# A change to a kernel

A Trainium2 kernel in raw Bass. Each change is traced through the code before it is run; then its result is given, and at the end why.

## The inputs

From the reference program:

~~~python
kernel_name = 'mk_sandwich_d1_jaxref_r4_cb061b'
_drawn_inputs = setup_inputs
def setup_inputs(seed: int=0):
    np.random.seed(seed)
    _w = jnp.asarray
    def _L0_attn_setup():
        import jax, jax.numpy as jnp
        import numpy as np
        import math
        DIM = 256
        HEADS = 16
        HEAD_DIM = DIM // HEADS
        B, N = (1, 1024)
        key = jax.random.key(seed)
        k1, k2, k3, k4 = jax.random.split(key, 4)
        content = jax.random.normal(k1, (B, N, DIM), dtype=jnp.float32)
        Wq = jnp.eye(DIM, dtype=jnp.float32) + 0.02 * jax.random.normal(k2, (DIM, DIM), dtype=jnp.float32)
        Wk = jnp.eye(DIM, dtype=jnp.float32) + 0.02 * jax.random.normal(k3, (DIM, DIM), dtype=jnp.float32)
        Wv = jnp.eye(DIM, dtype=jnp.float32) + 0.02 * jax.random.normal(k4, (DIM, DIM), dtype=jnp.float32)
        return {'content': content, 'Wq': Wq, 'Wk': Wk, 'Wv': Wv}
    _L0_attn_in = _L0_attn_setup()
    def _L0_ffn_setup():
        import jax, jax.numpy as jnp
        import numpy as np
        B, S, D = (4, 512, 256)
        E, K = (8, 2)
        DFF = 4 * D
        key = jax.random.key(seed)
        k1, k2, k3, k4 = jax.random.split(key, 4)
        x = jax.random.normal(k1, (B, S, D), dtype=jnp.float32)
        router_w = jax.random.normal(k2, (D, E), dtype=jnp.float32) * (1.0 / np.sqrt(D))
        w_fc = jax.random.normal(k3, (E, D, DFF), dtype=jnp.float32) * (1.0 / np.sqrt(D))
        w_proj = jax.random.normal(k4, (E, DFF, D), dtype=jnp.float32) * (1.0 / np.sqrt(DFF))
        return {'x': x, 'router_w': router_w, 'w_fc': w_fc, 'w_proj': w_proj}
    _L0_ffn_in = _L0_ffn_setup()
    _d = {'L0_attn_content': _L0_attn_in['content'], 'L0_attn_Wq': _L0_attn_in['Wq'], 'L0_attn_Wk': _L0_attn_in['Wk'], 'L0_attn_Wv': _L0_attn_in['Wv'], 'L0_ffn_router_w': _L0_ffn_in['router_w'], 'L0_ffn_w_fc': _L0_ffn_in['w_fc'], 'L0_ffn_w_proj': _L0_ffn_in['w_proj']}
    _x0 = _d['L0_attn_content']
    _d['L0_attn_content'] = jax.random.normal(jax.random.fold_in(jax.random.key(seed), 1), (4, 1024, 256), dtype=_x0.dtype)
    del _x0
    return _d
def setup_inputs(seed=0):
    import zlib
    import numpy as np
    out = dict(_drawn_inputs(seed))
    spreads = {}
    factors = {}
    for name, (base, spread) in spreads.items():
        noise = np.random.default_rng([zlib.crc32(name.encode()), seed]).standard_normal(out[name].shape)
        drawn = base * np.exp(spread * noise) if base else spread * noise
        out[name] = jnp.asarray(drawn.astype(out[name].dtype))
    for name, factor in factors.items():
        out[name] = (out[name] * factor).astype(out[name].dtype)
    return out
~~~

## The kernel

This version passes the check below. Parts that the changes do not touch are left out, as marked.

~~~python
import concourse.bass as bass
from concourse import mybir
from contextlib import ExitStack
def sandwich(nc, x_d, wq_d, wk_d, wv_d, router_d, wfc_d, wproj_d, out_d):
    F32, BF16, I32, U32 = mybir.dt.float32, mybir.dt.bfloat16, mybir.dt.int32, mybir.dt.uint32
    ACT = mybir.ActivationFunctionType
    ALU = mybir.AluOpType
    AX = mybir.AxisListType
    ds = bass.ds
    P = 128
    NB, N, D = x_d.shape
    H, DH = 16, D // 16
    KC = D // P
    QT = N // P
    NH = NB * H
    TT = NB * QT
    E, _, FF = wfc_d.shape
# ... lines 18 to 24 stand in the diff
    TERMS = 6
    SROWS = TERMS * DH
    Q_SCALE = DH ** -0.5
    EPS = 1e-5
# ... lines 29 to 38 stand in the diff
            return ctx.enter_context(nc.sbuf_tensor(name, shape, dt))
        def sem(name):
            return ctx.enter_context(nc.semaphore(name))
        wfc = sb("wfc", [P, E * WSTEP])
        arena = sb("arena", [P, E * WSTEP])
        yx = sb("yx", [P, TT, D])
        x1 = sb("x1", [P, TT, D])
        KB = 256
        GH = 4
# ... lines 48 to 50 left out
        v_sb = arena[:, 0:NH * QT * DH]
        a0 = NH * QT * DH
        slots = [arena[:, a0:a0 + 2 * GQK], arena[:, a0 + 2 * GQK:a0 + 4 * GQK], wfc[:, 6 * WSTEP:8 * WSTEP]]
# ... lines 54 to 59 stand in the diff
                 for s in range(NET)]
        w0 += NET * GH * 512
        md_sb = [wfc[:, w0 + s * GH * P:w0 + (s + 1) * GH * P].rearrange("p (h q) -> p h q", h=GH) for s in range(NET)]
        w0 += NET * GH * P
        vh = [wfc[:, w0 + s * GH * QT * VW:w0 + (s + 1) * GH * QT * VW].rearrange("p (h i d) -> p h i d", h=GH, d=VW)
# ... lines 65 to 85 left out
        stats = sb("stats", [P, 2, TPC, 6])
        mv = sb("mv", [P, 2, TPC, 2])
        std = sb("std", [P, 2, TPC])
        rstd = sb("rstd", [P, 2, TPC])
# ... lines 90 to 102 left out
        pause = sb("pause", [P, 1])
# ... lines 104 to 106 left out
        rt = sb("rt", [P, N])
        TE = TPC * E
# ... lines 109 to 118 stand in the diff
        gtmp = sb("gtmp", [P, TT])
        iota_e = sb("iota_e", [P, E])
        lower = sb("lower", [P, P], BF16)
        ones = sb("ones", [P, P], BF16)
        thr = sb("thr", [P, TT])
        cnt = sb("cnt", [P, E])
        ntile = sb("ntile", [P, E])
        tle = sb("tle", [P, E, E])
        endt = sb("endt", [P, E])
# ... lines 128 to 142 stand in the diff
        tmp_e = sb("tmp_e", [P, E, E])
        x2T_f = x2T[:, :, :].rearrange("p k t -> p (k t)")
# ... lines 145 to 151 stand in the diff
            nonlocal o
            o += n
            return ym[:, o - n:o]
        xslot = [piece(D) for _ in range(2)]
        yslot = [piece(D) for _ in range(2)]
# ... lines 157 to 163 stand in the diff
        s_w = sem("s_w")
        s_ident = sem("s_ident")
        s_const = sem("s_const")
# ... lines 167 to 192 left out
        s_ST = sem("s_ST")
# ... lines 194 to 197 left out
        s_poc = sem("s_poc")
        s_T4 = sem("s_T4")
# ... lines 200 to 207 stand in the diff
        s_vary = sem("s_vary")
        s_rsy = sem("s_rsy")
# ... lines 210 to 214 left out
        s_x2 = sem("s_x2")
# ... lines 216 to 220 left out
        s_ex2 = sem("s_ex2")
        s_oh = sem("s_oh")
# ... lines 223 to 232 stand in the diff
        s_fc = sem("s_fc")
# ... lines 234 to 236 left out
        s_hed = sem("s_hed")
# ... lines 238 to 250 stand in the diff
        NGR = NH // GH
        MROW = 96
        MR = 3 * QT
        assert SROWS == MROW and N == 1024 and NGR == 16 and QT == 8
        HQ = QT // 2
        HALVES = (1, 0)
        BURSTS = tuple((i, 1) for i in range(QT)) + tuple((i, 0) for i in range(HQ))
        NBU = len(BURSTS)
        NCH = (NBU + HQ) * GH
        LAG_M, LAG_E, LAG_B = 9, 10, 9
        NPC = 1
# ... lines 262 to 310 left out
        G = TT // TPC
        LN_STEP, TAIL_END = 8, 49
        at_stats = [LN_STEP * g + 1 for g in range(G)]
# ... lines 314 to 316 left out
        at_turn_x = [x + LN_STEP + 6 for x in at_stats]
# ... lines 318 to 324 stand in the diff
            if not isinstance(p, int) or p < NGR:
# ... lines 326 to 333 stand in the diff
            eng.wait_ge(s, v)
        def groups(eng, body):
            for p in range(NSL):
                body(p, p)
            with eng.Fori(0, (NGR - 1 - NSL) // NSL) as r:
# ... lines 339 to 353 left out
        def _(sp):
# ... lines 355 to 398 left out
            with sp.Fori(0, (NGR - 1 - NSL) // NSL) as r:
                for u in range(NSL):
                    sp.wait_ge(s_ST, NCH * (NSL * r + (u + 1)))
                    load_group(NSL * r + (NSL + u), u)
            sp.wait_ge(s_ST, NCH * (NGR - NSL))
            load_group(NGR - 1, (NGR - 1) % NSL)
            def load_wproj(e):
                sp.dma_start(arena[:, e * WSTEP:(e + 1) * WSTEP].rearrange("p (c d) -> p c d", c=FC),
# ... lines 407 to 469 stand in the diff
            pool.memset(dmask[:, :], 0.0).then_inc(s_const, 1)
            pool.memset(zero8[:, :], 0.0).then_inc(s_const, 1)
            for u in range(NSL):
                pool.memset(vh[u], 1.0).then_inc(s_const, 1)
            pool.wait_ge(s_const, 8 + NSL)
            for u in range(NSL):
                pool.memset(ks[u][MROW:MROW + MR], 1.0).then_inc(s_const, 1)
            pool.wait_ge(s_const, 8 + 2 * NSL)
# ... lines 478 to 492 stand in the diff
                               base=0, pattern=[[-1, P]], channel_multiplier=1).then_inc(s_ident, 1)
            pool.affine_select(out=lower[:, :], in_=lower[:, :], compare_op=ALU.is_gt, fill=0.0,
                               base=0, pattern=[[1, P]], channel_multiplier=-1).then_inc(s_const, 1)
            pool.affine_select(out=causal[:, :], in_=causal[:, :], compare_op=ALU.is_ge, fill=0.0, base=0,
                               pattern=[[1, P]], channel_multiplier=-1).then_inc(s_const, 1)
            pool.affine_select(out=identb[:, :], in_=identb[:, :], compare_op=ALU.not_equal, fill=1.0,
                               base=0, pattern=[[-1, P]], channel_multiplier=1).then_inc(s_const, 1)
            for part in range(3):
                if part:
                    pool.wait_ge(s_const, NCONST - 3 + part)
                pool.affine_select(out=dmask[:, :], in_=dmask[:, :], compare_op=ALU.not_equal, fill=1.0,
                                   base=-MROW - QT * part, pattern=[[-1, QT]],
                                   channel_multiplier=1).then_inc(s_const, 1)
            pool.affine_select(out=tle[:, :, :], in_=tle[:, :, :], compare_op=ALU.is_ge, fill=0.0,
                               base=0, pattern=[[1, E], [-1, E]], channel_multiplier=0).then_inc(s_const, 1)
# ... lines 508 to 516 left out
            pool.wait_ge(s_const, NCONST)
            def add_x1(g):
# ... lines 519 to 521 left out
                pool.tensor_tensor(x1[:, g * TPC:(g + 1) * TPC, :], x1[:, g * TPC:(g + 1) * TPC, :],
# ... lines 523 to 543 stand in the diff
                        if not live(p, back):
# ... lines 545 to 549 left out
                        pool.tensor_tensor(parts_[:, 0, :], nm, zero8[:, :], ALU.add).then_inc(s_sp, 1)
                        pool.wait_ge(s_sp, 4 * h + 1)
                        pool.tensor_tensor(mres[:, s, :], nm, parts_[:, 0, :], ALU.subtract).then_inc(s_sp, 1)
# ... lines 553 to 574 left out
                    for b, back in due(at_mask, k):
# ... lines 576 to 578 left out
                        pool.wait_ge(s_expB, NCH * g + (chunk_of(b, GH - 1) + 1))
                        wait_pos(pool, s_pv, NBU * g + b - NET + 1)
                        q = upper(b) - P
                        pool.tensor_tensor(md_sb[b % NET], et_sb[b % NET][:, :, q:q + P], causal[:, :].unsqueeze(1).to_broadcast([P, GH, P]),
                                           ALU.mult).then_inc(s_mask, 1)
                        pool.wait_ge(s_mask, NDG * g + sum(diagonal(x) for x in range(b + 1)))
                    for g in tail(at_rs, p, k):
# ... lines 586 to 616 stand in the diff
            nc.scalar.activation(warm[:, 0:1], cst0[:, 0:1], ACT.Sqrt).then_inc(s_warm, 1)
            def root_c(n, s):
                act.wait_ge(s_var, n + 1)
                nc.scalar.activation(std[:, s, :], mv[:, s, :, 1], ACT.Sqrt).then_inc(s_std, 1)
            def copy_xn(n, s):
                act.wait_ge(s_xt, KC * n + 1)
                wait_pos(act, s_v, 2 * (n - 1))
                nc.scalar.copy(xnT[s][:, 0, :], bk(0)).then_inc(s_xta, 1)
# ... lines 625 to 651 left out
            def body(p, u):
                for k in range(U):
# ... lines 654 to 663 left out
                    for c, back in due(at_chunk, k):
# ... lines 665 to 668 left out
                        if is_corner(c):
# ... lines 670 to 672 left out
                            nc.scalar.activation(bk(ebank(c)), bk(ebank(c)), ACT.Exp,
                                                 accum_out=den_u[:, (u - back) % NSL, hl, i:i + 1]).then_inc(s_expB, 1)
                            continue
                        b, hl = divmod(3 * (c // 4) + c % 4, GH)
                        wait_pos(act, s_pv, NBU * g + b - NET + 1)
                        nc.scalar.activation(et_sb[b % NET][:, hl, :], bk(ebank(c)), ACT.Exp).then_inc(s_expB, 1)
# ... lines 679 to 684 stand in the diff
            nc.scalar.activation(warm[:, 1:2], cst0[:, 0:1], ACT.Gelu).then_inc(s_warm, 1)
            def mix(t):
                for hf in range(2):
                    act.wait_ge(s_fc, 2 * t + hf + 1)
                    wait_pos(act, s_ht, 2 * t)
                    nc.scalar.activation(hid[:, hf * 512:(hf + 1) * 512], bk(1 + hf), ACT.Gelu).then_inc(s_ge, 1)
                act.wait_ge(s_ht, 2 * t + 1)
                wait_pos(act, s_pr, t)
                nc.scalar.copy(hidT[:, 0:4, :], bk(3).rearrange("p (c t) -> p c t", c=4)).then_inc(s_hea, 1)
            mix(0)
            with act.Fori(1, NT) as t:
# ... lines 696 to 705 stand in the diff
            pe.wait_ge(s_ident, 1)
# ... lines 707 to 757 left out
            def pieces(p, u, k):
                for n, back in due(at_piece, k):
                    if not live(p, back):
                        continue
                    b, piece = divmod(n, NPC)
# ... lines 763 to 803 left out
            rank = bk(3)[:, 0:(TT + 1) * E].rearrange("p (t e) -> p t e", e=E)
# ... lines 805 to 857 left out
            pe.wait_ge(s_const, NCONST)
            groups(pe, body)
            pe.wait_ge(s_expB, NCH * NGR)
            pe.wait_ge(s_norm, 2 * NGR)
            for g in range(min(in_tail(at_logits), in_tail(at_count) + 1), G):
                if g >= in_tail(at_turn_x):
                    turn_x(g)
                if g >= in_tail(at_logits):
                    logits(g)
# ... lines 867 to 872 stand in the diff
                pe.wait_ge(s_xs[s], 16 * (t // 2 + 1) if isinstance(t, int) else t * 8 + 8 * (2 - s))
                wait_pos(pe, s_me, t)
                for kc in range(KC):
                    ins = nc.tensor.transpose(bk(0)[:, kc * P:(kc + 1) * P], xslot[s][:, kc * P:(kc + 1) * P],
                                              ident[:, :])
                ins.then_inc(s_mt, 1)
# ... lines 879 to 928 left out
        def _(dve):
# ... lines 930 to 996 left out
            rank = bk(3)[:, 0:(TT + 1) * E].rearrange("p (t e) -> p t e", e=E)
            def choose(g):
                tiles, n = ds(g * TPC, TPC), CRT * g
# ... lines 1000 to 1015 left out
                for j in range(TOPK):
                    ins = nc.vector.tensor_tensor(oh[:, j, tiles, :],
                                                  choice[:, :, j].unsqueeze(2).to_broadcast([P, TPC, E]),
                                                  iota_e[:, :].unsqueeze(1).to_broadcast([P, TPC, E]), ALU.is_equal)
                ins.then_inc(s_rt, 1)
                dve.wait_ge(s_rt, n + 5)
                nc.vector.tensor_tensor(oh_bf[:, tiles, :], oh[:, 0, tiles, :], oh[:, 1, tiles, :],
                                        ALU.add).then_inc(s_oh, 1)
# ... lines 1024 to 1041 stand in the diff
                    dve.wait_ge(s_const, NCONST)
                    dve.wait_ge(s_norm, 2 * (NGR - QT // 2))
                if g == G - QT // TPC:
                    dve.wait_ge(s_norm, 2 * NGR)
                if y:
                    ln_bn(rows(yx, g), 0, s_bny)
# ... lines 1048 to 1121 left out
            def link(ins):
                n_r[0] += 1
                ins.then_inc(s_r, 1)
# ... lines 1125 to 1170 stand in the diff
                nc.vector.tensor_copy(xsT[:, :, :], bk(0)[:, 0:KC * P].rearrange("p (k t) -> p k t", k=KC))\
                  .then_inc(s_me, 1)
            def copy_h(t):
                dve.wait_ge(s_ht, 2 * t + 2)
                wait_pos(dve, s_pr, t)
                nc.vector.tensor_copy(hidT[:, 4:8, :], bk(4).rearrange("p (c t) -> p c t", c=4)).then_inc(s_hed, 1)
# ... lines 1177 to 1192 left out
            NL3 = (NT - 4) // 2
            with dve.Fori(0, NL3) as q:
                mix(2 * q + 3, 1)
# ... lines 1196 to 1242 stand in the diff
    import concourse.bacc as _bacc
# ... lines 1244 to 1256 left out
~~~

## The check

Each version is built for the chip and then run in the instruction-level simulator with its race detector on. The run must end, and the outputs must be finite and agree with the reference within bounds. A version can fail by a data race, a semaphore race, a deadlock, NaN or inf, wrong values, a read of memory that it has not written, or a refusal by the build. The simulator fills memory that was never written with NaN and refuses most reads of bytes that still belong to an earlier tile. The race detector takes semaphore waits and drains, with what follows from them, as order. Queue order serves between TensorE's matmuls and transposes, except in the row-tile case below; on another engine it does not order a compute instruction's write after an earlier compute instruction's read, whatever the distance. It also counts as data races, when nothing orders them, two engines on one PSUM bank and 32-partition quadrant, reads included; two matmuls from different row tiles of one tiling mode into one bank and quadrant; and two Pool instructions in which different Q7 cores both read or both write the same 16 partitions, the cores being counted from each operand's start partition. A wait on an engine's compute instruction covers its earlier compute instructions. Most reads of SBUF or PSUM bytes last written under another tensor's name are refused, padding included.

## Change 1, to the kernel above

~~~diff
--- before.py
+++ after.py
@@ -18,7 +18,7 @@
     FC = FF // P
     TOPK = 2
     NT = TT * TOPK + E - 1
-    REG = NB * N + P
+    NTOK = NB * N
     CT = 512
     TPC = CT // P
     CPB = N // CT
@@ -29,10 +29,12 @@
     WSTEP = KC * FF
     assert WSTEP == FC * D and CPB == 2 and N == 1024
     qk_d = nc.dram_tensor("qk_parts", [2, 3, NB * D, N], BF16, kind="Internal").ap()
-    xs_d = nc.dram_tensor("expert_in", [E * REG, D], F32, kind="Internal").ap()
-    ys_d = nc.dram_tensor("expert_out", [NT * P, D], F32, kind="Internal").ap()
+    x2_d = nc.dram_tensor("expert_in", [NTOK, D], F32, kind="Internal").ap()
+    ys_d = nc.dram_tensor("expert_out", [TOPK * NTOK + P, D], F32, kind="Internal").ap()
     x_t = x_d.rearrange("b (i p) d -> p (b i) d", p=P)
     out_t = out_d.rearrange("b (i p) d -> p (b i) d", p=P)
+    x2_t = x2_d.rearrange("(t p) d -> p t d", p=P)
+    ys_t = ys_d[0:TOPK * NTOK, :].rearrange("(j t p) d -> p t j d", j=TOPK, p=P)
     ctx = ExitStack()
     with ctx:
         def sb(name, shape, dt=F32):
@@ -54,6 +56,14 @@
         assert a0 + 4 * GQK <= E * WSTEP and 2 * GQK == 2 * WSTEP
         qs = [sl[:, 0:GQK].bitcast(BF16).rearrange("p (h n) -> p h n", h=GH) for sl in slots]
         ks = [sl[:, GQK:2 * GQK].bitcast(BF16).rearrange("p (h n) -> p h n", h=GH) for sl in slots]
+        NPR = TOPK * TT
+        lo1 = arena[:, 6 * WSTEP:8 * WSTEP].bitcast(BF16).rearrange("p (j t l) -> p j t l", j=TOPK, l=P)
+        lo1_n = arena[:, 6 * WSTEP:8 * WSTEP].bitcast(BF16).rearrange("p (n l) -> p n l", l=P)
+        PCE, HSL = 16, 2
+        HW3 = PCE * 3 * NT // 2
+        hi1 = [arena[:, 4 * WSTEP + s * HW3:4 * WSTEP + (s + 1) * HW3].bitcast(BF16)
+               .rearrange("p (n v c) -> p n v c", v=3, c=NT) for s in range(HSL)]
+        assert NPR * P == 4 * WSTEP and HSL * HW3 <= 2 * WSTEP and NPR % PCE == 0
         NET = 3
         w0 = 0
         et_sb = [wfc[:, w0 + s * GH * 512:w0 + (s + 1) * GH * 512].rearrange("p (h q) -> p h q", h=GH)
@@ -109,10 +119,8 @@
         lg = rt[:, 0:TE].rearrange("p (t e) -> p t e", e=E)
         top = rt[:, TE:TE + TPC * 8].rearrange("p (t e) -> p t e", e=8)
         topi = rt[:, 2 * TE:2 * TE + TPC * 8].bitcast(U32).rearrange("p (t e) -> p t e", e=8)
-        slot_e = rt[:, 3 * TE:4 * TE].rearrange("p (t e) -> p t e", e=E)
         slot_j = rt[:, 4 * TE:6 * TE].rearrange("p (j t e) -> p j t e", j=TOPK, e=E)
         choice = rt[:, 6 * TE:6 * TE + TPC * TOPK].rearrange("p (t j) -> p t j", j=TOPK)
-        zero = rt[:, 256:256 + D]
         oh = rt[:, 512:512 + TOPK * TT * E].rearrange("p (j t e) -> p j t e", j=TOPK, e=E)
         oh_bf = sb("oh_bf", [P, TT, E], BF16)
         gate = sb("gate", [P, TOPK, TT])
@@ -128,15 +136,16 @@
         base = sb("base", [P, E])
         posf = sb("posf", [P, TOPK, TT])
         posd = sb("posd", [P, TOPK, TT])
-        pos_in = sb("pos_in", [P, TOPK, TT], I32)
-        pos = sb("pos", [P, TOPK, TT], I32)
-        region = sb("region", [P, E])
-        padf = sb("padf", [1, E])
-        pad = sb("pad", [1, E], I32)
-        assert 3 * NT <= 256
-        first, valid, rowf = [rt[0:1, i * NT:(i + 1) * NT] for i in range(3)]
-        row = sb("row", [1, NT], I32)
-        iota_t = sb("iota_t", [1, NT])
+        lof = sb("lof", [P, TOPK, TT])
+        iota_l = sb("iota_l", [P, P])
+        loi = sb("loi", [P, 2, TOPK, TPC], I32)
+        iota_c = sb("iota_c", [P, NT])
+        vtab = sb("vtab", [P, TOPK, TT])
+        pcol = sb("pcol", [P, 1])
+        trash = sb("trash", [P, 1])
+        colf = rt[:, 0:TOPK * TT].rearrange("p (j t) -> p j t", j=TOPK)
+        tok, dest = rt[:, 512:512 + NT].bitcast(I32), rt[:, 640:640 + NT].bitcast(I32)
+        df, dpad = rt[:, 256:256 + NT], rt[:, 384:384 + NT]
         tabf = sb("tabf", [1, NT])
         tab = sb("tab", [1, NT], I32)
         x2T = sb("x2T", [P, KC, CT])
@@ -145,7 +154,6 @@
         tmp = x2T_f[:, 0:TOPK * TT * E].rearrange("p (j t e) -> p j t e", j=TOPK, e=E)
         tmp_t = x2T_f[:, TT * E:2 * TT * E].rearrange("p (e t) -> p e t", e=E)
         tmp_n = x2T_f[0:1, 0:NT * E].rearrange("p (t e) -> p t e", e=E)
-        NG = 8
         ym = yx_f if NB == 4 else pa
         o = 0
         def piece(n):
@@ -157,7 +165,8 @@
         hid = piece(FF)
         hidT = piece(FF).rearrange("p (c t) -> p c t", c=FC)
         xsT = piece(KC * P).rearrange("p (k t) -> p k t", k=KC)
-        ct = [piece(2 * D).rearrange("p (j d) -> p j d", j=2) for _ in range(NG)]
+        yv = wfc[:, :].rearrange("p (t j d) -> p t j d", j=TOPK, d=D)
+        negm = sb("negm", [P, 2, TPC])
         ps = ctx.enter_context(nc.psum_tensor("ps", [P, 8, 512], F32))
         def bk(i):
             return ps[:, i, :]
@@ -200,8 +209,6 @@
         s_rc = sem("s_rc")
         s_norm = sem("s_norm")
         s_zero = sem("s_zero")
-        s_xsz = sem("s_xsz")
-        s_pad = sem("s_pad")
         s_xin = sem("s_xin")
         s_wp = sem("s_wp")
         s_bny = sem("s_bny")
@@ -223,10 +230,17 @@
         s_rank = sem("s_rank")
         s_rt = sem("s_rt")
         s_rp = sem("s_rp")
-        s_pos = sem("s_pos")
-        s_pos2 = sem("s_pos2")
+        s_lo = sem("s_lo")
+        s_lo1 = sem("s_lo1")
+        s_x2w = sem("s_x2w")
+        s_hi = sem("s_hi")
+        s_hip = sem("s_hip")
+        s_hiv = sem("s_hiv")
+        s_inv = sem("s_inv")
+        s_tok = sem("s_tok")
+        s_dest = sem("s_dest")
+        s_gate = sem("s_gate")
         s_tab = sem("s_tab")
-        s_sc = sem("s_sc")
         s_xs = [sem("s_xs0"), sem("s_xs1")]
         s_mt = sem("s_mt")
         s_me = sem("s_me")
@@ -238,13 +252,16 @@
         s_pr = sem("s_pr")
         s_yo = sem("s_yo")
         s_ys = [sem("s_ys0"), sem("s_ys1")]
-        s_g = [sem(f"s_g{i}") for i in range(NG)]
+        s_yl = [sem(f"s_yl{i}") for i in range(TT // TPC)]
+        s_ysc = sem("s_ysc")
         s_cf = sem("s_cf")
-        s_cb = sem("s_cb")
         s_var3 = sem("s_var3")
         s_std3 = sem("s_std3")
+        s_rs3 = sem("s_rs3")
+        s_nm = sem("s_nm")
+        s_ap = sem("s_ap")
         s_o = sem("s_o")
-        s_out = [sem(f"s_out{i}") for i in range(NG)]
+        s_out = sem("s_out")
         s_warm = sem("s_warm")
         block = ctx.enter_context(nc.Block())
         U = GH * QT
@@ -318,7 +335,6 @@
         at_copy_x = [x + 1 for x in at_turn_x]
         at_logits = [x + 2 for x in at_turn_x]
         at_count = [x + 2 * LN_STEP + 6 for x in at_stats]
-        at_scatter = [3 * LN_STEP + 6 + n for n in range(G * TPC * TOPK)]
         def in_tail(at):
             return sum(x < TAIL_END for x in at)
         def tail(at, p, k):
@@ -326,8 +342,9 @@
                 return []
             return [n for n, x in enumerate(at[:in_tail(at)]) if x == U * (p - NGR) + k]
         assert in_tail(at_stats) == in_tail(at_apply) and in_tail(at_stats) * TPC <= TT - QT
-        CRT, CRP = 5, 3
+        CRT, CRP = 5, 2
         NCONST = 26
+        NZERO = 5
         def wait_pos(eng, s, v):
             if isinstance(v, int) and v <= 0:
                 return
@@ -407,63 +424,39 @@
                              wproj_d[e].rearrange("(c p) d -> p c d", p=P)).then_inc(s_wp, 16)
             assert (NGR - 3) % NSL == 1 and (NGR - 2) % NSL == 2 and (NGR - 1) % NSL == 0 and a0 == 4 * WSTEP
             sp.wait_ge(s_ST, NCH * (NGR - 2))
-            for e in (6, 7):
-                load_wproj(e)
             sp.wait_ge(s_vc, NGR)
             for e in range(4):
                 load_wproj(e)
             sp.wait_ge(s_ST, NCH * (NGR - 1))
             for c in range(6 * KC, 8 * KC):
                 load_wfc(c)
-            sp.wait_ge(s_ST, NCH * NGR)
-            for e in (4, 5):
-                load_wproj(e)
             sp.wait_ge(s_pv, NBU * NGR)
             for c in range(4 * KC):
                 load_wfc(c)
             sp.wait_ge(s_T4, 2 * NGR)
             for c in range(4 * KC, 6 * KC):
                 load_wfc(c)
-            sp.wait_ge(s_pad, 1)
-            sp.wait_ge(s_zero, 2)
-            with sp.Fori(0, E) as e:
-                at = sp.value_load(pad[0:1, ds(e, 1)], min_val=0, max_val=E * REG - P)
-                sp.dma_start(xs_d[ds(at, P), :], zero).then_inc(s_xsz, 16)
-            def fetch(t, s):
-                at = sp.value_load(row[0:1, ds(t, 1)], min_val=0, max_val=E * REG - P)
-                sp.dma_start(xslot[s], xs_d[ds(at, P), :]).then_inc(s_xs[s], 16)
-            sp.wait_ge(s_tab, 1)
-            sp.wait_ge(s_xsz, 16 * E)
-            sp.wait_ge(s_sc, 16 * TT * TOPK)
+            for g in range(TT // TPC):
+                sp.wait_ge(s_x2, g + 1)
+                sp.dma_start(x2_t[:, g * TPC:(g + 1) * TPC, :], yx[:, g * TPC:(g + 1) * TPC, :]).then_inc(s_x2w, 16)
+            sp.wait_ge(s_inv, NPR // PCE)
+            for e in range(4, E):
+                load_wproj(e)
             for s in range(2):
-                fetch(s, s)
-            def store_tile(t, s):
-                sp.wait_ge(s_yo, t + 1)
-                sp.dma_start(ys_d[ds(t * P, P), :], yslot[s]).then_inc(s_ys[s], 16)
-            def load_tile(t, s):
-                sp.wait_ge(s_mt, t - 1)
-                fetch(t, s)
-            load_tile(2, 0)
-            NL = (NT - 3) // 2
-            with sp.Fori(0, NL) as q:
-                for s in range(2):
-                    load_tile(2 * q + 3 + s, 1 - s)
-                    store_tile(2 * q + s, s)
-            for t in range(2 * NL + 3, NT):
-                load_tile(t, t % 2)
-            for t in range(2 * NL, NT):
-                store_tile(t, t % 2)
-            with sp.Fori(0, TT // NG) as g:
-                for j in range(NG):
-                    sp.wait_ge(s_o, NG * g + j + 1)
-                    sp.dma_start(out_t[:, ds(NG * g + j, 1), :], ct[j][:, 1:2, :]).then_inc(s_out[j], 16)
-            for j in range(NG):
-                sp.wait_ge(s_out[j], 16 * TT // NG)
+                sp.wait_ge(s_ys[s], 16 * ((NT + 1 - s) // 2))
+            for q in range(TT // TPC):
+                for j in range(TOPK):
+                    sp.dma_start(yv[:, q * TPC:(q + 1) * TPC, j, :], ys_t[:, q * TPC:(q + 1) * TPC, j, :])\
+                      .then_inc(s_yl[q], 16)
+            for q in range(TT // TPC):
+                sp.wait_ge(s_o, q + 1)
+                sp.dma_start(out_t[:, q * TPC:(q + 1) * TPC, :], x1[:, q * TPC:(q + 1) * TPC, :]).then_inc(s_out, 16)
+            sp.wait_ge(s_out, 16 * TT // TPC)
         @block.gpsimd
         def _(pool):
             pool.memset(ident[:, :], 0.0).then_inc(s_const, 1)
             pool.memset(lower[:, :], 1.0).then_inc(s_const, 1)
-            pool.memset(tle[:, :, :], 1.0).then_inc(s_const, 1)
+            pool.memset(tle[:, :, :], float(P)).then_inc(s_const, 1)
             pool.memset(ones[:, :], 1.0).then_inc(s_const, 1)
             pool.memset(causal[:, :], 1.0).then_inc(s_const, 1)
             pool.memset(identb[:, :], 0.0).then_inc(s_const, 1)
@@ -478,15 +471,20 @@
             pool.memset(vone[:, 0:DH], 0.0).then_inc(s_const, 1)
             pool.memset(vone[:, DH:VW], 1.0).then_inc(s_const, 1)
             pool.memset(cst0[:, :], 0.0).then_inc(s_zero, 1)
-            pool.memset(zero, 0.0).then_inc(s_zero, 1)
             pool.memset(mhalf[:, :], -0.5).then_inc(s_zero, 1)
+            pool.iota(iota_l[:, :], [[1, P]], base=0, channel_multiplier=0,
+                      allow_small_or_imprecise_dtypes=True).then_inc(s_zero, 1)
+            pool.iota(pcol[:, :], [[0, 1]], base=0, channel_multiplier=1,
+                      allow_small_or_imprecise_dtypes=True).then_inc(s_zero, 1)
+            pool.iota(trash[:, :], [[0, 1]], base=TOPK * NTOK + P, channel_multiplier=1,
+                      allow_small_or_imprecise_dtypes=True).then_inc(s_zero, 1)
             pool.iota(iota_e[:, :], [[1, E]], base=0, channel_multiplier=0,
                       allow_small_or_imprecise_dtypes=True).then_inc(s_const, 1)
-            pool.iota(region[:, :], [[REG, E]], base=0, channel_multiplier=0,
+            pool.iota(vtab[:, :, :], [[1, NPR]], base=1, channel_multiplier=0,
                       allow_small_or_imprecise_dtypes=True).then_inc(s_const, 1)
             pool.iota(thr[:, :], [[P, TT]], base=0, channel_multiplier=0,
                       allow_small_or_imprecise_dtypes=True).then_inc(s_const, 1)
-            pool.iota(iota_t[:, :], [[1, NT]], base=0, channel_multiplier=0,
+            pool.iota(iota_c[:, :], [[P, NT]], base=0, channel_multiplier=0,
                       allow_small_or_imprecise_dtypes=True).then_inc(s_const, 1)
             pool.wait_ge(s_const, NCONST - 6)
             pool.affine_select(out=ident[:, :], in_=ident[:, :], compare_op=ALU.not_equal, fill=1.0,
@@ -523,21 +521,13 @@
                                    yx[:, g * TPC:(g + 1) * TPC, :], ALU.add).then_inc(s_add, 1)
             def roots(g):
                 if g == 0:
-                    pool.wait_ge(s_zero, 3)
+                    pool.wait_ge(s_zero, NZERO)
                 if g < G:
                     pool.wait_ge(s_vary, g + 1)
                     pool.tensor_tensor(rstd[:, 0, :], mv[:, 0, :, 1], mhalf[:, :], ALU.pow).then_inc(s_rsy, 1)
                 if g > 0:
                     pool.wait_ge(s_varx, g)
                     pool.tensor_tensor(rstd[:, 1, :], mv[:, 1, :, 1], mhalf[:, :], ALU.pow).then_inc(s_rsx, 1)
-            def scatter(n):
-                t, j = divmod(n, TOPK)
-                if n % (TPC * TOPK) == 0:
-                    pool.wait_ge(s_x2, t // TPC + 1)
-                    pool.wait_ge(s_pos, t // TPC + 1)
-                pool.indirect_dma_start(out=xs_d, in_=yx[:, t, :], in_offset=None,
-                                        out_offset=bass.IndirectOffsetOnAxis(ap=pos_in[:, j, t:t + 1], axis=0))\
-                    .then_inc(s_sc, 16)
             def body(p, u):
                 for k in range(U):
                     for hl, back in due(at_parts, k):
@@ -586,31 +576,38 @@
                         roots(g)
                     for g in tail(at_add, p, k):
                         add_x1(g)
-                    for n in tail(at_scatter, p, k):
-                        scatter(n)
             groups(pool, body)
-            n0, per = in_tail(at_scatter), TPC * TOPK
             for g in range(in_tail(at_add), G + 1):
-                for n in range(n0, (g - 3) * per):
-                    scatter(n)
-                n0 = (g - 3) * per
                 if g >= in_tail(at_rs):
                     roots(g)
                 if g < G:
                     add_x1(g)
-            for n in range(n0, G * per):
-                scatter(n)
-            pool.wait_ge(s_pos2, 1)
-            for s in range(2):
-                pool.wait_ge(s_ys[s], 16 * ((NT + 1 - s) // 2))
-            for t in range(TT):
-                if t >= NG:
-                    pool.wait_ge(s_o, t - NG + 1)
-                    pool.wait_ge(s_out[t % NG], 16 * (t // NG))
-                for j in range(TOPK):
-                    pool.indirect_dma_start(out=ct[t % NG][:, j, :], out_offset=None, in_=ys_d,
-                                            in_offset=bass.IndirectOffsetOnAxis(ap=pos[:, j, t:t + 1], axis=0))\
-                        .then_inc(s_g[t % NG], 16)
+            def gather(t):
+                if t >= 2:
+                    pool.wait_ge(s_mt, t - 1)
+                pool.indirect_dma_start(out=xslot[t % 2], out_offset=None, in_=x2_d,
+                                        in_offset=bass.IndirectOffsetOnAxis(ap=tok[:, t:t + 1], axis=0))\
+                    .then_inc(s_xs[t % 2], 16)
+            def scatter(t):
+                pool.wait_ge(s_yo, t + 1)
+                if t:
+                    pool.wait_ge(s_ys[(t - 1) % 2], 16 * ((t - 1) // 2 + 1))
+                pool.indirect_dma_start(out=ys_d, in_=yslot[t % 2], in_offset=None,
+                                        out_offset=bass.IndirectOffsetOnAxis(ap=dest[:, t:t + 1], axis=0))\
+                    .then_inc(s_ys[t % 2], 16)
+            pool.wait_ge(s_x2w, 16 * G)
+            pool.wait_ge(s_tok, 1)
+            for t in range(3):
+                gather(t)
+            pool.wait_ge(s_dest, 1)
+            for t in range(NT):
+                if t + 3 < NT:
+                    gather(t + 3)
+                scatter(t)
+            for q in range(TT // TPC):
+                pool.wait_ge(s_ap, q + 1)
+                pool.tensor_tensor(x1[:, q * TPC:(q + 1) * TPC, :], x1[:, q * TPC:(q + 1) * TPC, :],
+                                   yv[:, q * TPC:(q + 1) * TPC, 1, :], ALU.add).then_inc(s_o, 1)
         @block.scalar
         def _(act):
             act.wait_ge(s_zero, 1)
@@ -679,6 +676,10 @@
             groups(act, body)
             for g in range(in_tail(at_copy_x), G):
                 copy_x2(g)
+            for q in range(NPR // PCE):
+                act.wait_ge(s_hi, q + 1)
+                nc.scalar.activation(hi1[q % HSL][:, :, 0, :], hi1[q % HSL][:, :, 2, :], ACT.Copy,
+                                     scale=pcol[:, 0:1]).then_inc(s_hip, 1)
             act.wait_ge(s_warm, 2)
             act.wait_ge(s_d2, TT // TPC)
             nc.scalar.activation(gtmp[:, :], gtmp[:, :], ACT.Exp).then_inc(s_ex2, 1)
@@ -696,10 +697,29 @@
                 mix(t)
             act.wait_ge(s_warm, 3)
             nc.scalar.activation(warm[:, 0:1], cst0[:, 0:1], ACT.Sqrt).then_inc(s_warm, 1)
-            with act.Fori(0, TT // 2) as q:
-                for s in range(2):
-                    act.wait_ge(s_var3, 2 * q + s + 1)
-                    nc.scalar.activation(std[:, s, 0:1], mv[:, s, 0, 1:2], ACT.Sqrt).then_inc(s_std3, 1)
+            def scale(q):
+                if q == 0:
+                    act.wait_ge(s_gate, 1)
+                act.wait_ge(s_yl[q], 16 * TOPK)
+                for t in range(q * TPC, (q + 1) * TPC):
+                    ins = nc.scalar.activation(yv[:, t, 0, :], yv[:, t, 0, :], ACT.Copy, scale=gate[:, 0, t:t + 1])
+                ins.then_inc(s_ysc, 1)
+            def root_y(q):
+                act.wait_ge(s_var3, q + 1)
+                nc.scalar.activation(std[:, q % 2, :], mv[:, q % 2, :, 1], ACT.Sqrt).then_inc(s_std3, 1)
+            def apply_y(q):
+                act.wait_ge(s_nm, q + 1)
+                for t in range(TPC):
+                    ins = nc.scalar.activation(yv[:, q * TPC + t, 1, :], yv[:, q * TPC + t, 0, :], ACT.Identity,
+                                               scale=rstd[:, q % 2, t:t + 1], bias=negm[:, q % 2, t:t + 1])
+                ins.then_inc(s_ap, 1)
+            scale(0)
+            scale(1)
+            for q in range(TT // TPC):
+                root_y(q)
+                if q + 2 < TT // TPC:
+                    scale(q + 2)
+                apply_y(q)
             act.wait_ge(s_warm, 4)
         @block.tensor
         def _(pe):
@@ -867,6 +887,17 @@
                 if g - 1 >= in_tail(at_count):
                     count(g - 1)
             count(G - 1)
+            for q in range(NPR // PCE):
+                if q == 0:
+                    pe.wait_ge(s_lo1, G)
+                pe.wait_ge(s_hip, q + 1)
+                pe.wait_ge(s_hiv, q + 1)
+                for n in range(PCE):
+                    ins = nc.tensor.matmul(bk(7)[:, 0:2 * NT], lo1_n[:, q * PCE + n, :],
+                                           hi1[q % HSL][:, n, 0:2, :].rearrange("p v c -> p (v c)"),
+                                           start=(q == 0 and n == 0), stop=(q * PCE + n == NPR - 1),
+                                           skip_group_check=True)
+                ins.then_inc(s_inv, 1)
             pe.wait_ge(s_tab, 1)
             pe.wait_ge(s_wfc, 16 * E * KC)
             def transpose_x(t, s):
@@ -1024,18 +1055,27 @@
             def place(g):
                 tiles, n = ds(g * TPC, TPC), CRP * g
                 dve.wait_ge(s_rank, g + 1)
-                nc.vector.tensor_tensor(slot_e, rank[:, tiles, :], region[:, :].unsqueeze(1).to_broadcast([P, TPC, E]),
-                                        ALU.add).then_inc(s_rp, 1)
+                for j in range(TOPK):
+                    ins = nc.vector.tensor_tensor(slot_j[:, j], oh[:, j, tiles, :], rank[:, tiles, :], ALU.mult)
+                ins.then_inc(s_rp, 1)
                 dve.wait_ge(s_rp, n + 1)
-                for j in range(TOPK):
-                    ins = nc.vector.tensor_tensor(slot_j[:, j], oh[:, j, tiles, :], slot_e, ALU.mult)
-                ins.then_inc(s_rp, 1)
-                dve.wait_ge(s_rp, n + 2)
                 for j in range(TOPK):
                     ins = nc.vector.tensor_reduce(posf[:, j, tiles], slot_j[:, j], AX.X, ALU.add)
                 ins.then_inc(s_rp, 1)
-                dve.wait_ge(s_rp, n + 3)
-                nc.vector.tensor_copy(pos_in[:, :, tiles], posf[:, :, tiles]).then_inc(s_pos, 1)
+                dve.wait_ge(s_rp, n + 2)
+                nc.vector.tensor_copy(loi[:, 0, :, :], posf[:, :, tiles]).then_inc(s_lo, 1)
+                dve.wait_ge(s_lo, 3 * g + 1)
+                nc.vector.tensor_scalar(loi[:, 1, :, :], loi[:, 0, :, :], P - 1, None, ALU.bitwise_and).then_inc(s_lo, 1)
+                dve.wait_ge(s_lo, 3 * g + 2)
+                nc.vector.tensor_copy(lof[:, :, tiles], loi[:, 1, :, :]).then_inc(s_lo, 1)
+                if g == 0:
+                    dve.wait_ge(s_zero, NZERO)
+                    dve.wait_ge(s_ST, NCH * (NGR - 2))
+                dve.wait_ge(s_lo, 3 * g + 3)
+                for j in range(TOPK):
+                    ins = nc.vector.tensor_tensor(lo1[:, j, tiles, :], lof[:, j, tiles].unsqueeze(2).to_broadcast([P, TPC, P]),
+                                                  iota_l[:, :].unsqueeze(1).to_broadcast([P, TPC, P]), ALU.is_equal)
+                ins.then_inc(s_lo1, 1)
             def ln_first(g):
                 y, x = g < G, 0 < g <= G
                 if g == 0:
@@ -1125,46 +1165,64 @@
                 dve.wait_ge(s_r, n_r[0])
             dve.wait_ge(s_rank, G)
             link(nc.vector.tensor_copy(cnt[:, :], rank[:, TT, :]))
-            link(nc.vector.tensor_tensor(padf[:, :], cnt[0:1, :], region[0:1, :], ALU.add))
-            nc.vector.tensor_copy(pad[:, :], padf[:, :]).then_inc(s_pad, 1)
             place(G - 1)
-            dve.wait_ge(s_ex2, 1)
-            link(nc.vector.tensor_scalar(gate[:, 1, :], gtmp[:, :], 1.0, None, ALU.add))
-            link(nc.vector.reciprocal(gate[:, 0, :], gate[:, 1, :]))
-            link(nc.vector.tensor_tensor(gate[:, 1, :], gate[:, 0, :], gtmp[:, :], ALU.mult))
             link(nc.vector.tensor_tensor(tmp_t[:, :, :], cnt[:, :].unsqueeze(2).to_broadcast([P, E, TT]),
                                          thr[:, :].unsqueeze(1).to_broadcast([P, E, TT]), ALU.is_gt))
             link(nc.vector.tensor_reduce(ntile[:, :], tmp_t[:, :, :], AX.X, ALU.add))
             link(nc.vector.tensor_tensor(tmp_e[:, :, :], tle[:, :, :], ntile[:, :].unsqueeze(1).to_broadcast([P, E, E]),
                                          ALU.mult))
             link(nc.vector.tensor_reduce(endt[:, :], tmp_e[:, :, :], AX.X, ALU.add))
-            link(nc.vector.tensor_tensor(base[:, :], endt[:, :], ntile[:, :], ALU.subtract))
-            link(nc.vector.tensor_tensor(tmp_n[:, :, :], endt[0:1, :].unsqueeze(1).to_broadcast([1, NT, E]),
-                                         iota_t[:, :].unsqueeze(2).to_broadcast([1, NT, E]), ALU.is_le))
-            link(nc.vector.tensor_reduce(tabf[:, :], tmp_n[:, :, :], AX.X, ALU.add))
-            link(nc.vector.tensor_tensor(tmp_n[:, :, :], tmp_n[:, :, :],
-                                         ntile[0:1, :].unsqueeze(1).to_broadcast([1, NT, E]), ALU.mult))
-            link(nc.vector.tensor_reduce(first[:, :], tmp_n[:, :, :], AX.X, ALU.add))
-            link(nc.vector.tensor_scalar(valid[:, :], tabf[:, :], float(E), float(P), ALU.is_lt, ALU.mult))
-            link(nc.vector.tensor_tensor(rowf[:, :], iota_t[:, :], first[:, :], ALU.subtract))
-            link(nc.vector.tensor_tensor(rowf[:, :], rowf[:, :], valid[:, :], ALU.mult))
-            link(nc.vector.tensor_scalar(tabf[:, :], tabf[:, :], float(E - 1), None, ALU.min))
-            link(nc.vector.tensor_scalar(first[:, :], tabf[:, :], float(REG), None, ALU.mult))
-            link(nc.vector.tensor_tensor(rowf[:, :], rowf[:, :], first[:, :], ALU.add))
-            link(nc.vector.tensor_copy(row[:, :], rowf[:, :]))
-            link(nc.vector.tensor_scalar(tabf[:, :], tabf[:, :], float(WSTEP), None, ALU.mult))
-            nc.vector.tensor_copy(tab[:, :], tabf[:, :]).then_inc(s_tab, 1)
-            link(nc.vector.tensor_scalar(base[:, :], base[:, :], float(P), None, ALU.mult))
-            link(nc.vector.tensor_tensor(base[:, :], base[:, :], region[:, :], ALU.subtract))
+            link(nc.vector.scalar_tensor_tensor(out=base[:, :], in0=ntile[:, :], scalar=float(-P), in1=endt[:, :],
+                                                op0=ALU.mult, op1=ALU.add))
             for j in range(TOPK):
                 ins = nc.vector.tensor_tensor(tmp[:, j], oh[:, j], base[:, :].unsqueeze(1).to_broadcast([P, TT, E]),
                                               ALU.mult)
+            nc.vector.tensor_tensor(posf[:, :, :], posf[:, :, :], lof[:, :, :], ALU.subtract)
             link(ins)
             for j in range(TOPK):
                 ins = nc.vector.tensor_reduce(posd[:, j, :], tmp[:, j], AX.X, ALU.add)
             link(ins)
-            link(nc.vector.tensor_tensor(posd[:, :, :], posd[:, :, :], posf[:, :, :], ALU.add))
-            nc.vector.tensor_copy(pos[:, :, :], posd[:, :, :]).then_inc(s_pos2, 1)
+            link(nc.vector.tensor_tensor(colf[:, :, :], posd[:, :, :], posf[:, :, :], ALU.add))
+            colf_n = rt[:, 0:TOPK * TT]
+            vtab_n = vtab[:, :, :].rearrange("p j t -> p (j t)")
+            def hot(q):
+                wait_pos(dve, s_inv, q - HSL + 1)
+                nc.vector.tensor_tensor(hi1[q % HSL][:, :, 2, :],
+                                        colf_n[:, q * PCE:(q + 1) * PCE].unsqueeze(2).to_broadcast([P, PCE, NT]),
+                                        iota_c[:, :].unsqueeze(1).to_broadcast([P, PCE, NT]),
+                                        ALU.is_equal).then_inc(s_hi, 1)
+            def hot_v(q):
+                dve.wait_ge(s_hi, q + 1)
+                nc.vector.tensor_tensor(hi1[q % HSL][:, :, 1, :], hi1[q % HSL][:, :, 2, :],
+                                        vtab_n[:, q * PCE:(q + 1) * PCE].unsqueeze(2).to_broadcast([P, PCE, NT]),
+                                        ALU.mult).then_inc(s_hiv, 1)
+            dve.wait_ge(s_ST, NCH * NGR)
+            for q in range(HSL):
+                hot(q)
+            for q in range(HSL):
+                hot_v(q)
+            link(nc.vector.tensor_tensor(tmp_n[:, :, :], endt[0:1, :].unsqueeze(1).to_broadcast([1, NT, E]),
+                                         iota_c[0:1, :].unsqueeze(2).to_broadcast([1, NT, E]), ALU.is_le))
+            for q in range(HSL, NPR // PCE):
+                hot(q)
+                hot_v(q)
+            link(nc.vector.tensor_reduce(tabf[:, :], tmp_n[:, :, :], AX.X, ALU.add))
+            link(nc.vector.tensor_scalar(tabf[:, :], tabf[:, :], float(E - 1), float(WSTEP), ALU.min, ALU.mult))
+            nc.vector.tensor_copy(tab[:, :], tabf[:, :]).then_inc(s_tab, 1)
+            inv_p, inv_v = bk(7)[:, 0:NT], bk(7)[:, NT:2 * NT]
+            dve.wait_ge(s_inv, NPR // PCE)
+            link(nc.vector.tensor_scalar(df, inv_v, float(P), float(-P), ALU.mult, ALU.add))
+            link(nc.vector.tensor_tensor(df, df, inv_p, ALU.add))
+            link(nc.vector.tensor_scalar(dpad, df, float(NTOK), float(-NTOK), ALU.is_ge, ALU.mult))
+            nc.vector.scalar_tensor_tensor(out=tok[:, :], in0=df, scalar=0.0, in1=dpad,
+                                           op0=ALU.max, op1=ALU.add).then_inc(s_tok, 1)
+            dve.wait_ge(s_tok, 1)
+            link(nc.vector.tensor_scalar(dpad, df, 0.0, trash[:, 0:1], ALU.is_lt, ALU.mult))
+            nc.vector.tensor_tensor(dest[:, :], df, dpad, ALU.add).then_inc(s_dest, 1)
+            dve.wait_ge(s_ex2, 1)
+            link(nc.vector.tensor_scalar(gate[:, 1, :], gtmp[:, :], 1.0, None, ALU.add))
+            link(nc.vector.reciprocal(gate[:, 0, :], gate[:, 1, :]))
+            nc.vector.tensor_tensor(gate[:, 1, :], gate[:, 0, :], gtmp[:, :], ALU.mult).then_inc(s_gate, 1)
             def copy_x(t):
                 dve.wait_ge(s_mt, t + 1)
                 wait_pos(dve, s_fc, 2 * t)
@@ -1196,47 +1254,38 @@
                 mix(2 * q + 4, 0)
             for t in range(2 * NL3 + 3, NT + 1):
                 mix(t, t % 2)
-            def combine(t, j, front, back):
-                jn, f, b = (j + 1) % NG, (j + 1) % 2, j % 2
-                y0, y1 = ct[jn][:, 0:1, :], ct[jn][:, 1:2, :]
-                z0, z1 = ct[j][:, 0:1, :], ct[j][:, 1:2, :]
-                tn = t + 1
-                if front:
-                    dve.wait_ge(s_g[jn], 32 * (tn // NG + 1) if isinstance(t, int) else
-                                (32 // NG) * (tn - jn) + 32)
-                    nc.vector.tensor_scalar(y0, y0, gate[:, 0, ds(tn, 1)], None, ALU.mult).then_inc(s_cf, 1)
-                if back:
-                    dve.wait_ge(s_std3, t + 1)
-                    nc.vector.reciprocal(rstd[:, b, 0:1], std[:, b, 0:1]).then_inc(s_cb, 1)
-                if front:
-                    dve.wait_ge(s_cf, 4 * tn + 1)
-                    nc.vector.scalar_tensor_tensor(out=y0, in0=y1, scalar=gate[:, 1, ds(tn, 1)], in1=y0,
-                                                   op0=ALU.mult, op1=ALU.add).then_inc(s_cf, 1)
-                if back:
-                    dve.wait_ge(s_cb, 2 * t + 1)
-                    nc.vector.tensor_scalar(z0, z0, mv[:, b, 0, 0:1], rstd[:, b, 0:1],
-                                            ALU.subtract, ALU.mult).then_inc(s_cb, 1)
-                if front:
-                    dve.wait_ge(s_cf, 4 * tn + 2)
-                    nc.vector.bn_stats(stats[:, f, 0, :], y0).then_inc(s_cf, 1)
-                if back:
-                    dve.wait_ge(s_cb, 2 * t + 2)
-                    nc.vector.tensor_tensor(z1, z0, x1[:, ds(t, 1), :], ALU.add).then_inc(s_o, 1)
-                if front:
-                    dve.wait_ge(s_cf, 4 * tn + 3)
-                    nc.vector.memset(pause[:, :], 0.0)
-                    nc.vector.bn_aggr(mv[:, f, 0, :], stats[:, f, 0, :]).then_inc(s_cf, 1)
-                    dve.wait_ge(s_cf, 4 * tn + 4)
-                    nc.vector.tensor_scalar(mv[:, f, 0, 1:2], mv[:, f, 0, 1:2], EPS, None, ALU.add)\
-                      .then_inc(s_var3, 1)
-            combine(-1, NG - 1, True, False)
-            if TT > NG:
-                with dve.Fori(0, TT // NG - 1) as g:
-                    for j in range(NG):
-                        combine(NG * g + j, j, True, True)
-            for j in range(NG):
-                t = TT - NG + j
-                combine(t, j, t + 1 < TT, True)
+            NQ, CF = TT // TPC, 1 + 2 * TPC
+            def mix_y(q):
+                dve.wait_ge(s_ysc, q + 1)
+                for t in range(q * TPC, (q + 1) * TPC):
+                    ins = nc.vector.scalar_tensor_tensor(out=yv[:, t, 0, :], in0=yv[:, t, 1, :],
+                                                         scalar=gate[:, 1, t:t + 1], in1=yv[:, t, 0, :],
+                                                         op0=ALU.mult, op1=ALU.add)
+                ins.then_inc(s_cf, 1)
+            def spread(q):
+                dve.wait_ge(s_cf, CF * q + 1)
+                for t in range(TPC):
+                    nc.vector.bn_stats(stats[:, q % 2, t, :], yv[:, q * TPC + t, 0, :]).then_inc(s_cf, 1)
+                dve.wait_ge(s_cf, CF * q + 1 + TPC)
+                nc.vector.memset(pause[:, :], 0.0)
+                for t in range(TPC):
+                    nc.vector.bn_aggr(mv[:, q % 2, t, :], stats[:, q % 2, t, :]).then_inc(s_cf, 1)
+                dve.wait_ge(s_cf, CF * (q + 1))
+                nc.vector.tensor_scalar(mv[:, q % 2, :, 1], mv[:, q % 2, :, 1], EPS, None, ALU.add).then_inc(s_var3, 1)
+            def scales(q):
+                dve.wait_ge(s_std3, q + 1)
+                wait_pos(dve, s_ap, q - 1)
+                nc.vector.reciprocal(rstd[:, q % 2, :], std[:, q % 2, :]).then_inc(s_rs3, 1)
+                dve.wait_ge(s_rs3, q + 1)
+                nc.vector.scalar_tensor_tensor(out=negm[:, q % 2, :], in0=mv[:, q % 2, :, 0], scalar=-1.0,
+                                               in1=rstd[:, q % 2, :], op0=ALU.mult, op1=ALU.mult).then_inc(s_nm, 1)
+            dve.wait_ge(s_gate, 1)
+            for q in range(NQ):
+                mix_y(q)
+                if q:
+                    scales(q - 1)
+                spread(q)
+            scales(NQ - 1)
 _INS = ['L0_attn_content', 'L0_attn_Wq', 'L0_attn_Wk', 'L0_attn_Wv', 'L0_ffn_router_w', 'L0_ffn_w_fc', 'L0_ffn_w_proj']
 def kernel(**inputs):
     import numpy as _np
~~~

### Trace

1. The hunks, in order.
   - `REG` gives way to `NTOK` = 4096. `x2_d` has 4096 rows and `ys_d` 8320.
   - `lo1` lies on arena 6W..8W and two `hi1` slots on 4W.. (W = WSTEP = 2048 floats). The `rt` views `colf`, `tok`, `dest`, `df`, `dpad` are new, as are the small tables. `yv` covers all of `wfc`.
   - Semaphores are replaced, `CRP` is 2, and `NZERO` is 5.
   - SP stores x2, delays wproj 4..7, and loads and stores in eight batches.
   - Pool has new iotas, gathers, scatters and a final add.
   - ACT makes `hi1` row 0 and runs scale, root and apply. PE runs 64 matmuls into bank 7.
   - DVE has a new `place`, the inversion, and the batched final normalisation.

2. Sizes: NPR = 64, NT = 71, and HW3 = 16·3·71/2 = 1704 floats. Two slots take 3408 of 4096, and lo1 takes 64·128 bf16 = 4096 floats. All asserts hold. The new SBUF names add about 1.4 KB and the removed ones free about 1.2 KB. The growth is a few hundred bytes; the full total cannot be formed.

3. Is arena free when `lo1` is written? Slot 1 is 6W..8W and its last group is 13. `dve.wait_ge(s_ST, NCH * (NGR - 2))` means groups 0..13 are finished. The call is in the tail, after group 15 has been fed, so this wait creates no cycle. Slot 0 serves group 15, and `hot` follows `dve.wait_ge(s_ST, NCH * NGR)`. SP no longer loads wproj 4..7 before `sp.wait_ge(s_inv, NPR // PCE)`, which is 4, the final matmul batch. PE itself waited on `s_hip` and `s_hiv`, so the ACT and DVE reads are covered too. This closes.

4. `place`, g = 0: `slot_j` is the product, waited at s_rp 1; posf is waited at 2. Then s_lo reaches 1, 2, 3 with a wait between each step. At g = 1 the write of `loi[:,0]` follows its reader, waited at s_lo 2. The write of `loi[:,1]` follows its reader, waited at s_lo 3. At g = 7 the values are 22, 23, 24. The PE guard on the rank bank is left out; the first s_rp instruction still contains the rank reads, and `CRP` is a named constant.
   The `bitwise_and` is on int32 data with the integer 127. The Trainium skill says bit mode takes a raw 32-bit immediate; an integer immediate on an integer tile is the form that fits. How the builder encodes it is not printed, so a small risk stays.

5. Constants: s_zero receives cst0, mhalf, iota_l, pcol, trash, which is 5. s_const still receives four iotas, so 26 stands. `vtab` is [P,2,32] with pattern `[[1, NPR]]`; 64 elements match 64, though the ranks differ. ACT reads pcol after s_hi, which follows DVE's wait for NZERO.

6. Column arithmetic: tle holds 128 where allowed, so endt is 128 times the end tile. base = endt − 128·ntile is 128 times the first tile. posf − lof is 128·floor(pos/128), so colf = 128·column, compared with iota_c = 128·c. Tab counts `endt <= 128c`, is capped at 7, and is multiplied by 2048. All are exact in fp32.
   The posf subtraction has no increment and follows the `ins` that `link(ins)` marks. Is it covered before colf? The next link marks the later posd reduce, and its wait covers the subtraction. Closed. colf overwrites lg and top, whose DVE readers precede several waited links.

7. Inversion: `hot(0)`, `hot(1)`, then `hot_v(0)`, `hot_v(1)`. ACT multiplies by p ≤ 127, and vtab ≤ 64; both are exact in bf16. `hot(2)` waits s_inv 1, so slot 0 was read by PE batch 0, which itself waited for ACT and DVE. `hot(3)` waits 2. PE takes 16 matmuls a batch, one `start` at the first, and no other group is interleaved. Output columns 0..141 lie in bank 7. Each (row, column) receives at most one pair, so fp32 is exact.
   Earlier users of bank 7 on ACT and DVE precede s_hip and s_lo1. Could a later projection race with DVE's reads? PE first waits s_xs, the gather waits s_tok, and s_tok comes after both bank reads. Closed.

8. Decode: df = 128·(n+1) − 128 + p = j·4096 + token. An empty slot gives −128. tok is max(df,0) minus 4096 when df ≥ 4096, so 0..4095. Empty dest is −128 + 8192 + 128 + p = 8192 + p, inside 8320 rows. `tok` and `dest` overlay `oh`; its last read is the `tmp` product, covered by a link. dpad is rewritten only after `dve.wait_ge(s_tok, 1)`.

9. Can x2 in DRAM or yx race? SP stores each four tiles after s_x2, and Pool waits `s_x2w` = 128 before the first gather. Gather destinations lie in yx. PE's reads of yx precede s_inv and so s_tok. Other overlays (hid, xsT, yslot) are written only behind s_xs. Closed.

10. Pool tile loop: gathers 0 and 1 are free, and gather 2 waits s_mt 1. For t = 0 it does gather 3 (s_mt 2), then scatter 0 (s_yo 1). Middle t = 35: gather 38 (s_mt 37), then scatter 35. This is the same load-ahead of three that SP's old sequence used. Last t = 70: scatter 70 after s_ys[1] = 560.
    Do scatters collide on trash rows? Within one DMA the rows 8192 + p are distinct. Between DMAs `pool.wait_ge(s_ys[(t - 1) % 2], ...)` waits for full completion, the ordering the Trainium skill's DMA page asks for. Before gather 2, PE needs only tab, wfc and s_xs, none of which waits for Pool's later work.

11. SP then waits 16·36 = 576 and 16·35 = 560, so all scatters landed and PE's last wfc reads are behind them. Every row 0..8191 was scattered once. Each s_yl gets two DMAs, and ACT waits the full 32. Output stores total 8·16 = 128, as `16 * TT // TPC` gives.

12. Final phase: CF = 9. For q = 0 the waits are 1, 5, 9; for q = 7, 64, 68, 72. At q = 2, spread rewrites mv slot 0. ACT's root_y(0) was waited through s_std3, and negm(0) precedes later waited DVE instructions. root_y(2) waits s_var3 3, after reciprocal(0). rstd and negm at q = 2 wait s_ap 1, the apply of q = 0.
    Is there a cycle? apply_y(q) needs scales(q), which follows mix_y(q+1), whose scale(q+1) ACT has already issued. scales(q) needs only apply_y(q−2). At q = 7, `scales(NQ - 1)` serves the last apply. No cycle. apply writes plane 1 after mix_y read it; Pool adds it after s_ap; SP stores after s_o.

13. ACT before the mixture: the four `hi` trips come before Exp, and DVE waits s_ex2 only after the inversion. Gates are linked, s_gate is raised, and both consumers wait for it. The operands are legal as far as printed: `Copy` takes a [P,1] scale and `Identity` takes a scale and a bias. DVE instructions on bank 7 have one PSUM input each.

14. No fault follows from the printed lines. The riskiest new accesses are the one-hot tables over live attention slots, closed by the two `s_ST` waits, and the repeated trash rows, closed by the s_ys wait in `scatter`. What remains is builder acceptance of the integer mask and of the `vtab` iota pattern. The forecast is a pass.

Verdict before the run: it passes the check (chance of passing: 77 in 100).

### Result

The version passed the check. It also gave the right result on a Trainium2 chip.

## Why change 1 passed

A near version failed with a data race:

~~~text
RaceCondition: Single-core race (core 0)
WRITE(expert_out) without proper synchronization with prior op WRITE(expert_out) that updates s_ys1 to 544, but this WRITE only waited on s_ys1 >= 528. Both are SDMA packets (numbered per (queue, engine) ring, over the whole run, in the order their producers registered them): prior is packet #138 on SWDGE queue 0 (qPoolDynamic) engine 8; current is packet #139 on SWDGE queue 0 (qPoolDynamic) engine 8: same ring (engine 8), but no packet from #138 up to (not including) #139 carries DMB or WB, and a bit on the later packet itself orders nothing before it. Remedy: DMB or WB on the earlier packet  [cut]
[cut]
~~~

From that version to this one:

~~~diff
--- before.py
+++ after.py
@@ -591,4 +591,6 @@
             def scatter(t):
                 pool.wait_ge(s_yo, t + 1)
+                if t:
+                    pool.wait_ge(s_ys[(t - 1) % 2], 16 * ((t - 1) // 2 + 1))
                 pool.indirect_dma_start(out=ys_d, in_=yslot[t % 2], in_offset=None,
                                         out_offset=bass.IndirectOffsetOnAxis(ap=dest[:, t:t + 1], axis=0))\
~~~

The easiest place to break was `scatter`. An empty slot of a tile decodes to dest 8192 + p, because `trash` holds 8320 + p and `df` is −128. Two tiles with the same slot empty therefore write the same row of `ys_d`.

The line `pool.wait_ge(s_ys[(t - 1) % 2], 16 * ((t - 1) // 2 + 1))` makes each scatter wait for the full completion of the previous one, and by chaining for all earlier ones.

The near version lacks exactly that wait. Its message names two writes of `expert_out`: the prior one raises s_ys1 to 544 = 16·34, which is scatter 67. The later one had only s_ys1 >= 528, so it is likely scatter 68. With the line, scatter 68 waits for s_ys[1] = 544. The 528 likely comes from a guard on reuse of `yslot`, in left-out lines. That the shared rows are trash rows is likely too, since real destinations are unique.

The deciding rule is in the message, "no packet ... carries DMB or WB", and in the Trainium skill's page on DMA: DMAs on one engine and queue are not ordered, and the completion semaphore is the order. Whether the near version gives wrong output on a chip: not run. Only real rows are read back, through `ys_t`.

The trace in hindsight. Step 10 decided it: it asked whether scatters collide on the rows 8192 + p and closed the question with the s_ys wait, the one line the near version lacks. Step 3 (where `place` is called) and step 4 (the PE guard on the rank bank) rest partly on left-out lines. The build and the run settle the doubts of steps 4 and 14: the integer mask in `bitwise_and` and the `vtab` iota pattern `[[1, NPR]]` were accepted and gave right values, on the chip as well.

To carry over. When a change sends padding entries of successive indirect scatters to a shared set of dump rows, check that each scatter waits for the full completion count of the one before it; unique rows within one DMA and a shared queue do not order two DMAs' writes of the same row.
